# A change to a kernel

A Trainium2 kernel in raw Bass. Each change is traced through the code before it is run; then its result is given, and at the end why.

## The kernel

This version passes the check below. Parts that the changes do not touch are left out, as marked.

~~~python
from contextlib import ExitStack
import concourse.bass as bass
import numpy as np
from concourse import mybir
ALU = mybir.AluOpType
ACT = mybir.ActivationFunctionType
F32 = mybir.dt.float32
BF16 = mybir.dt.bfloat16
FP16 = mybir.dt.float16
I32 = mybir.dt.int32
AX = mybir.AxisListType
P = 128
B, C, H, W = 8, 64, 16, 16
NB = B // 2
PIX = H * W
COLS = NB * PIX
HC = COLS // 2
TILES = B * PIX // P
# ... lines 19 to 21 left out
E = 8
HD = 8
SCALES = 3
SAMPLES = 36
CG = 16
FH0, FH1, FH3 = 128, 256, 256
CAP = -(-5 * B * PIX // (4 * E))
TOPK = PIX // 2 - 1
# ... lines 30 to 48 stand in the diff
for _n, _s in enumerate(SECTIONS):
    _at = 0
    for _name, _cols in _s:
# ... lines 52 to 58 stand in the diff
        def sem(name):
            return ctx.enter_context(nc.semaphore(name))
        X = sb("X", [P, COLS])
        Y = sb("Y", [P, COLS])
        SQ = sb("SQ", [P, COLS])
        SD = sb("SD", [P, COLS])
        wconst = sb("wconst", [P, WIDTH[0]])
        wbuf = [sb(f"wbuf{i}", [P, max(w for n, w in enumerate(WIDTH) if n and n % 2 == i)]) for i in range(2)]
        wsb = [wconst if n == 0 else wbuf[n % 2] for n in range(len(SECTIONS))]
        PS = ctx.enter_context(nc.psum_tensor("PS", [P, 8 * 512], F32))
        def bank(n, cols=512):
            return PS[:, n * 512:n * 512 + cols]
        def wt(name, a=0, n=None, p0=0, p1=P):
            s, at, cols = AT[name]
            n = cols - a if n is None else n
            return wsb[s][p0:p1, at + a:at + a + n]
# ... lines 75 to 89 stand in the diff
            eng.wait_ge(dve_step, steps["dve"])
        def after_act(eng, ins):
            steps["act"] += 1
            ins.then_inc(act_step, 1)
            eng.wait_ge(act_step, steps["act"])
        def after_pool(eng, ins):
            steps["pool"] += 1
            ins.then_inc(pool_step, 1)
            eng.wait_ge(pool_step, steps["pool"])
        def ln_pe(pe, n):
            for h in range(2):
# ... lines 101 to 121 stand in the diff
            return a.rearrange("p (b r w) -> p b r w", b=2, r=H)
# ... lines 123 to 135 left out
        def tok(t):
            bh, r = t // (2 * NB), t % (2 * NB)
            return slice(C * bh, C * bh + C), slice(r * P, (r + 1) * P)
        with ExitStack() as sctx, nc.Block() as block:
# ... lines 140 to 145 left out
            VKD = sb("VKD", [P, SCALES, NB, 2, P], F32, sctx)
# ... lines 147 to 154 left out
            def _(sp):
                xv = x_dram.rearrange("(g b) c p -> g c b p", g=2)
                for g in range(2):
                    sp.dma_start(X[C * g:C * g + C, :].rearrange("c (b p) -> c b p", b=NB), xv[g]).then_inc(x_in, 16)
                for n in range(3):
                    load_weights(sp, n)
# ... lines 161 to 168 left out
                    pool.tensor_scalar(DG[:, m, :], wt("ident"), wt("dw3", m, 1), None, ALU.mult).then_inc(diag, 1)
# ... lines 170 to 379 left out
        def rank_dve(dve, PR, CMP, CMP2, RANK):
# ... lines 381 to 385 left out
            after(dve, dve.tensor_tensor(CMP2[:, :, :, :], ej, ee, ALU.is_equal))
# ... lines 387 to 422 stand in the diff
                    for i in range(4):
# ... lines 424 to 427 left out
                for q in range(2):
# ... lines 429 to 431 left out
                        mm = pe.transpose(o[0:3 * E, i * P:(i + 1) * P], CW3[:, t, :, :].rearrange("p s e -> p (s e)"), IDB[:, :])
# ... lines 433 to 463 stand in the diff
                ln_act(act, 1, "epst")
# ... lines 465 to 492 stand in the diff
                after(dve, dve.tensor_scalar(RANK[:, :, :], RANK[:, :, :], 2.0, None, ALU.is_lt))
                dve.tensor_tensor(LG[:, :, :], LG[:, :, :], RANK[:, :, :], ALU.mult).then_inc(cw_ready, 1)
# ... lines 495 to 500 left out
# ... lines 501 to 515 stand in the diff
# ... lines 516 to 518 left out
            PY = sb("PY", [P, TILES, 72], F32, sctx)
# ... lines 520 to 522 left out
            WC = sb("WC", [P, SAMPLES, TILES, 4], F32, sctx)
# ... lines 524 to 527 left out
            BC = sb("BC", [P, 2, 2048], FP16, sctx)
            OH = sb("OH", [P, 2, 2, 2048], FP16, sctx)
# ... lines 530 to 538 left out
            def _(sp):
                load_weights(sp, 4)
# ... lines 541 to 543 left out
            def _(pool):
                pool.memset(YP[:, :, :], 0.0).then_inc(y_pad, 1)
                for k in range(3):
                    pool.memset(HS3[k][:, :, :], 0.0).then_inc(h_pad, 1)
                for s in range(SAMPLES):
                    pool.wait_ge(u_ready, s + 1)
                    after_pool(pool, pool.tensor_tensor(V1[:, :, :, :], U[s % 2][:, :, 0:2, :], U[s % 2][:, :, 2:4, :], ALU.add))
                    if s >= 16 and s % 8 == 0:
                        pool.wait_ge(vt_ps, 4 * (s // 8 - 1))
                    pool.tensor_tensor(VAL[:, (s // 8) % 2, :, s % 8, :], V1[:, :, 0, :], V1[:, :, 1, :], ALU.add).then_inc(val_ready, 1)
                    steps["pool"] += 0
                    pool.wait_ge(val_ready, s + 1)
            @block.tensor
            def _(pe):
# ... lines 558 to 640 left out
                for bp in range(2):
# ... lines 642 to 650 stand in the diff
                ln_act(act, 2, "epsc")
                act.wait_ge(w_in[3], 16)
# ... lines 653 to 687 left out
            def _(dve):
# ... lines 689 to 694 left out
                dve.tensor_copy(IDH[:, :], wt("ident"))
# ... lines 696 to 735 left out
                        ins = dve.tensor_scalar(OH[:, s % 2, qh, :], BC[:, s % 2, :], wt("qidx", qh, 1), None, ALU.is_equal)
                    ins.then_inc(oh_ready, 1)
                def weigh(s):
# ... lines 739 to 741 left out
                    for half in range(2):
# ... lines 743 to 745 left out
                        ins = dve.tensor_tensor(o, src, w, ALU.mult)
                    ins.then_inc(u_ready, 1)
# ... lines 748 to 752 left out
                for bp in range(2):
# ... lines 754 to 761 stand in the diff
            JUNK = sb("JUNK", [P, 2, TILES, PIX], F32, sctx)
# ... lines 763 to 772 stand in the diff
            @block.tensor
            def _(pe):
# ... lines 775 to 784 stand in the diff
                    pe.matmul(bank(q), wt("ones"), DIAG[:, 4 * q:4 * q + 4, :], start=True, stop=True).then_inc(row_ps, 1)
                pe.wait_ge(dg2_ready, 1)
# ... lines 787 to 809 stand in the diff
                act.wait_ge(w_in[4], 16)
                for bp in range(2):
                    act.wait_ge(wm_ps, bp + 1)
# ... lines 813 to 828 stand in the diff
                    if t % 4 == 3:
                        ins.then_inc(dg_ready, 1)
                for t in range(TILES):
# ... lines 832 to 834 left out
                    ins = dve.scalar_tensor_tensor(out=JUNK[:, 1, t, :], in0=row, scalar=WCOL[:, t:t + 1],
# ... lines 836 to 841 left out
                for t in range(TILES):
                    ins = dve.tensor_scalar(DIAG2[:, t, :], wt("ident"), WSEL[:, t:t + 1], None, ALU.mult)
                ins.then_inc(dg2_ready, 1)
                after(dve, dve.tensor_tensor(X[:, :], X[:, :], Y[:, :], ALU.add))
                for bp in range(2):
                    c = slice(bp * HC, (bp + 1) * HC)
                    dve.wait_ge(hid_used, 4 * bp + 4)
                    dve.wait_ge(wm_in, bp + 1)
# ... lines 850 to 857 stand in the diff
            gbank = [4, 5, 6, 7, 0, 1, 2, 3]
            @block.sync
            def _(sp):
                load_weights(sp, 6)
            @block.tensor
            def _(pe):
                ln_pe(pe, 4)
                pe.wait_ge(ln_done, 10)
                pe.wait_ge(w_in[5], 16)
                for k in range(4):
                    for h in range(2):
                        pe.matmul(bank(gbank[2 * k + h]), wt("ssw", k * P, P), Y[:, h * HC:(h + 1) * HC],
                                  start=True, stop=True).then_inc(gate_ps, 1)
            @block.scalar
            def _(act):
                ln_act(act, 4, "epsc")
                act.wait_ge(w_in[5], 16)
                for k in range(4):
                    for h in range(2):
                        act.wait_ge(gate_ps, 2 * k + h + 1)
                        act.activation(GATES[k][:, h * HC:(h + 1) * HC], bank(gbank[2 * k + h]), ACT.Sigmoid,
                                       bias=wt("ssb", k, 1)).then_inc(gate_in, 1)
            @block.vector
            def _(dve):
# ... lines 882 to 889 left out
                dve.tensor_tensor(DG_[:, :], DG_[:, :], Y[:, :], ALU.mult)
# ... lines 891 to 898 stand in the diff
            WT = sb("WT", [E, PIX], F32, sctx)
# ... lines 900 to 902 left out
            BNT = [sb(f"BNT{i}", [P, E], F32, sctx) for i in range(2)]
# ... lines 904 to 912 left out
            def _(sp):
                load_weights(sp, 7)
# ... lines 915 to 988 left out
            def _(dve):
# ... lines 990 to 993 left out
                dve.tensor_copy(SEL2[:, :, :], wt("ident", 0, E, 0, E).rearrange("p (e o) -> p e o", o=1).broadcast_to([E, E, P]))
# ... lines 995 to 1010 left out
                for n in range(NU):
# ... lines 1012 to 1015 left out
                    dve.tensor_tensor(H2W[:, n % 2, :].rearrange("p (b n) -> p b n", b=2),
                                      H2[:, n % 2, :].rearrange("p (b n) -> p b n", b=2), w, ALU.mult).then_inc(weighted, 1)
                for h in range(2):
# ... lines 1019 to 1026 stand in the diff
            M = sb("M7", [P, 2, HC], F32, sctx)
            ACC = sb("ACC7", [P, COLS], F32, sctx)
            y_pad, pads, diag, ones_set, z_ps, z_in, r_ps, r_in, k_ps, k_used, o_ready, o_ps = (sem("s7_" + n) for n in (
# ... lines 1030 to 1033 left out
            def _(sp):
                load_weights(sp, 8)
            @block.gpsimd
            def _(pool):
                pool.memset(YP[:, :, :], 0.0).then_inc(y_pad, 1)
                for b in (ZP, OP):
                    pool.memset(b[:, :, :], 0.0).then_inc(pads, 1)
                pool.wait_ge(w_in[7], 16)
                for i, name in enumerate(("dwi", "dwo")):
                    for m in range(9):
                        pool.tensor_scalar(DGI[:, 9 * i + m, :], wt("ident"), wt(name, m, 1), None, ALU.mult).then_inc(diag, 1)
# ... lines 1045 to 1071 left out
            def _(act):
                ln_act(act, 6, "epsc")
                act.wait_ge(w_in[7], 16)
                act.wait_ge(pads, 1)
                for h in range(2):
                    act.wait_ge(z_ps, h + 1)
                    act.activation(pair(ZP, h, 2, 2), images(bank(4 + h)), ACT.Identity, bias=wt("dbi")).then_inc(z_in, 1)
                for h in range(2):
                    act.wait_ge(r_ps, h + 1)
                    act.activation(R[0:32, h * HC:(h + 1) * HC], bank(6 + h)[0:32, :], ACT.Relu, bias=wt("bred", 0, 1, 0, 32)).then_inc(r_in, 1)
            @block.vector
            def _(dve):
# ... lines 1084 to 1089 left out
                for n in range(18):
# ... lines 1091 to 1094 left out
                    dve.tensor_tensor(images(o), images(bank(n % 4)), pair(ZP, h, 1 + k // 3, 1 + k % 3), ALU.mult).then_inc(k_used, 1)
# ... lines 1096 to 1100 left out
                for h in range(2):
# ... lines 1102 to 1109 stand in the diff
            CMP2 = sb("CMP28", [P, TILES, E, E], F32, sctx)
            RANK = sb("RANK8", [P, TILES, E], F32, sctx)
            OH8 = sb("OH8", [P, TILES, E], F32, sctx)
# ... lines 1113 to 1120 stand in the diff
            MASK = sb("MASK8", [P, HC], I32, sctx)
            (g_ps, g_exp, g_sum, oh_ready, cum_ps, nm_ready, t_ps, t_in, yu_in, scale_ready, sc_ps, sc_in, hid_ps, hid_in_a, hid_in_v,
# ... lines 1123 to 1139 stand in the diff
                pe.matmul(bank(6, P), wt("tri"), oh, start=True, stop=True)
                pe.matmul(bank(7, P), wt("ones"), oh, start=True, stop=True).then_inc(cum_ps, 1)
                for k in range(2):
# ... lines 1143 to 1145 left out
                    for q in range(4):
                        for i in range(4):
                            mm = pe.transpose(bank(q)[0:E, i * P:(i + 1) * P], (OH8, RANK)[k][:, 4 * q + i, :], wt("ident"))
                        mm.then_inc(t_ps, 1)
# ... lines 1150 to 1186 stand in the diff
                act.activation(LG[:, :, :], LG[:, :, :], ACT.Exp).then_inc(g_sum, 1)
# ... lines 1188 to 1197 stand in the diff
                    act.activation(HID[:, n % 4, :], bank(2 + n % 4), ACT.Relu, bias=wt("b1_3", 2 * e + m, 1)).then_inc(hid_in_a, 1)
                for bp in range(2):
                    act.wait_ge(sc_ps, bp + 1)
                    act.activation(SCB[:, bp * HC:(bp + 1) * HC], bank(6 + bp), ACT.Copy).then_inc(sc_in, 1)
            @block.vector
            def _(dve):
                ln_dve(dve, 7, flat)
                dve.wait_ge(w_in[8], 16)
# ... lines 1206 to 1212 stand in the diff
                dve.tensor_scalar(OH8[:, :, :], RANK[:, :, :], 1.0, None, ALU.is_lt).then_inc(oh_ready, 1)
# ... lines 1214 to 1228 left out
                after(dve, dve.tensor_tensor(GATE[:, 0, :], GATE[:, 0, :], GATE[:, 1, :], ALU.mult))
                for t in range(TILES):
# ... lines 1231 to 1237 stand in the diff
                    dve.tensor_scalar(HID[:, n % 4, :], bank(2 + n % 4), wt("b1_3", 2 * e + m, 1), 0.0, ALU.add, ALU.max).then_inc(hid_in_v, 1)
# ... lines 1239 to 1252 left out
                    after(dve, dve.tensor_tensor(X[:, c], X[:, c], FIN[:, 1, :], ALU.add))
# ... lines 1254 to 1261 stand in the diff
                sp.wait_ge(stored, 32)
def pack_weights(v):
    packs = [np.zeros((P, w), np.float32) for w in WIDTH]
    def put(name, a, p0=0, at=0):
        a = np.asarray(a)
        a = a.reshape(a.shape[0], -1)
        s, c0, cols = AT[name]
        assert at + a.shape[1] <= cols, name
        packs[s][p0:p0 + a.shape[0], c0 + at:c0 + at + a.shape[1]] = a
    def twice(name, a, at=0):
        a = np.asarray(a)
        put(name, a.reshape(a.shape[0], -1), 0, at)
        put(name, a.reshape(a.shape[0], -1), 64, at)
    def diag2(name, a, at=0, width=None):
        width = width or a.shape[1]
        put(name, a, 0, at)
# ... lines 1278 to 1291 stand in the diff
    put("epsb", np.full((P, 1), 1e-3, f))
    ch = [np.array([g * 24 + j * HD + e for g in range(8) for e in range(HD)]) for j in range(3)]
# ... lines 1294 to 1302 left out
    for s, (w, b) in enumerate((("qkv_w", "qkv_b"), ("pw3_w", "pw3_b"), ("pw5_w", "pw5_b"))):
# ... lines 1304 to 1309 left out
        for j in range(3):
# ... lines 1311 to 1316 left out
            twice("pwkv", np.concatenate([m[1], m[2]], 1), ((s - 1) * 3 + j) * P)
    for s in range(SCALES):
# ... lines 1319 to 1332 stand in the diff
    for m in range(9):
# ... lines 1334 to 1339 left out
    for h in range(2):
        py = (pix // W + h * H // 2)[:, None] + (tap // 3 - 1)[None]
        px = (pix % W)[:, None] + (tap % 3 - 1)[None]
        put("pos", np.concatenate([py, px], 1).astype(f), 0, h * 72)
# ... lines 1344 to 1361 stand in the diff
    twice("wr2", v["L2_ffn_Wr"])
# ... lines 1363 to 1376 left out
    for k in range(9):
        a = np.broadcast_to(v["L3_conv_w_span"][k][:, None], (16, C))
        put("span", a, 0, k * P)
        put("span", a, 16, k * P + C)
# ... lines 1381 to 1387 stand in the diff
    for e in range(E):
# ... lines 1389 to 1400 stand in the diff
    nc = bacc.Bacc("TRN2", target_bir_lowering=False, num_devices=1)
    arrays = {"x_dram": np.ascontiguousarray(v["x"]).reshape(B, C, PIX)}
    x_dram = nc.dram_tensor("x_dram", (B, C, PIX), F32, kind="ExternalInput").ap()
    packs = []
    for n, a in enumerate(pack_weights(v)):
# ... lines 1406 to 1411 stand in the diff
~~~

## The check

Each version is built for the chip and then run in the instruction-level simulator with its race detector on. The run must end, and the outputs must be finite and agree with the reference within bounds. A version can fail by a data race, a semaphore race, a deadlock, NaN or inf, wrong values, a read of memory that it has not written, or a refusal by the build. The simulator fills memory that was never written with NaN and refuses most reads of bytes that still belong to an earlier tile.

## Change 1, to the kernel above

~~~diff
--- before.py
+++ after.py
@@ -30,19 +30,19 @@
 GSCALE = 4096.0
 BIG = 1.0e30
 SECTIONS = [
-    [("center", P), ("mean", P), ("ident", P), ("ones", P), ("half", 192), ("before", E * E), ("epsc", 1), ("epst", 1), ("epsa", 1), ("epsb", 1)],
+    [("center", P), ("mean32", 32), ("spread", 4 * P), ("ident", P), ("ones", P), ("before", E * E), ("epsc", 1), ("epst", 1), ("epsa", 1), ("epsb", 1)],
     [("wq3", 3 * P), ("bq3", 3), ("wkv", P), ("bkv", SCALES * P), ("dw5", 75), ("db5", 3), ("dw3", 27), ("db3", 3),
      ("pwq", 6 * P), ("bqq", 3), ("pwkv", 6 * P), ("proj", 3 * P), ("bproj", 1), ("vkmask", P)],
-    [("gate0", E), ("gb0", E), ("w1_0", E * FH0), ("b1_0", E), ("w2_0", E * 192), ("b2_0", 192),
+    [("gate0", 2 * E), ("gb0", E), ("w1_0", E * 2 * FH0), ("b1_0", E), ("w2_0", E * C), ("b2_0", C),
      ("sel24", E)],
     [("c1w", 9 * P), ("c1b", 1), ("c2w", 9 * 72), ("c2b", 72), ("pos", 2 * 72),
-     ("qidx", 2), ("wd", 5 * 192)],
-    [("wr1", 1), ("br1", 1), ("before1", 2 * PIX), ("w1_1", FH1), ("b1_1", 2), ("w2_1", 2 * 192), ("b2_1", 1)],
+     ("qidx", 2), ("wd", 5 * C)],
+    [("wr1", 2), ("br1", 1), ("before1", 2 * PIX), ("w1_1", 2 * FH1), ("b1_1", 2), ("w2_1", 2 * C), ("b2_1", 1)],
     [("ssw", 4 * P), ("ssb", 4)],
     [("wr2", E), ("br2", E), ("w1_2", E * P), ("w2_2", E * P), ("wo_2", E * P), ("bn1", 5 * E),
      ("bn2", 5 * E), ("bo2", P)],
     [("dwi", 9), ("dbi", 1), ("red", 32), ("bred", 1), ("span", 9 * P), ("dwo", 9), ("dbo", 1)],
-    [("gate3", E), ("gb3", E), ("tri", P), ("w1_3", E * FH3), ("b1_3", E * 2), ("w2_3", E * 2 * 192), ("b2_3", 192)],
+    [("gate3", 2 * E), ("gb3", E), ("tri", P), ("w1_3", E * FH3), ("b1_3", E * 2), ("w2_3", E * 2 * C), ("b2_3", C)],
 ]
 AT = {}
 WIDTH = []
@@ -52,7 +52,7 @@
         AT[_name] = (_n, _at, _cols)
         _at += _cols
     WIDTH.append(_at)
-def build(nc, x_dram, packs, out_dram, stages=8):
+def build(nc, x_dram, packs, out_dram):
     with ExitStack() as ctx:
         def sb(name, shape, dt=F32, where=None):
             return (where or ctx).enter_context(nc.sbuf_tensor(name, shape, dt))
@@ -75,15 +75,14 @@
         x_in = sem("x_in")
         w_in = [sem(f"w_in{n}") for n in range(len(SECTIONS))]
         stored = sem("stored")
-        ln_centered, ln_squared, ln_var, ln_sd, ln_done = (sem(n) for n in (
-            "ln_centered", "ln_squared", "ln_var", "ln_sd", "ln_done"))
+        ln_centered, ln_squared, ln_var, ln_sd, ln_rstd, ln_spread, ln_placed, ln_done = (sem(n) for n in (
+            "ln_centered", "ln_squared", "ln_var", "ln_sd", "ln_rstd", "ln_spread", "ln_placed", "ln_done"))
         dve_step = sem("dve_step")
         act_step = sem("act_step")
         pool_step = sem("pool_step")
         steps = {"dve": 0, "act": 0, "pool": 0}
         def load_weights(sp, n):
-            if n < len(SECTIONS) and n <= stages:
-                sp.dma_start(wsb[n][:, 0:WIDTH[n]], packs[n]).then_inc(w_in[n], 16)
+            sp.dma_start(wsb[n][:, 0:WIDTH[n]], packs[n]).then_inc(w_in[n], 16)
         def after(eng, ins):
             steps["dve"] += 1
             ins.then_inc(dve_step, 1)
@@ -101,21 +100,37 @@
                 pe.matmul(bank(h), wt("center"), X[:, h * HC:(h + 1) * HC], start=True, stop=True).then_inc(ln_centered, 1)
             for h in range(2):
                 pe.wait_ge(ln_squared, 2 * n + h + 1)
-                pe.matmul(bank(2 + h), wt("mean"), SQ[:, h * HC:(h + 1) * HC], start=True, stop=True).then_inc(ln_var, 1)
+                for q in range(4):
+                    mm = pe.matmul(bank(2 + h, P)[32 * q:32 * q + 32, :], wt("mean32"), SQ[:, h * HC + q * P:h * HC + (q + 1) * P],
+                                   start=True, stop=True, tile_position=(0, 32 * q))
+                mm.then_inc(ln_var, 1)
+            for h in range(2):
+                pe.wait_ge(ln_rstd, 2 * n + h + 1)
+                for q in range(4):
+                    mm = pe.matmul(bank(2 + h)[:, q * P:(q + 1) * P], wt("spread", q * P, P), SD[:, h * P:(h + 1) * P],
+                                   start=True, stop=True)
+                mm.then_inc(ln_spread, 1)
         def ln_act(act, n, eps):
             for h in range(2):
                 act.wait_ge(ln_centered, 2 * n + h + 1)
                 act.activation(SQ[:, h * HC:(h + 1) * HC], bank(h), ACT.Square).then_inc(ln_squared, 1)
             for h in range(2):
                 act.wait_ge(ln_var, 2 * n + h + 1)
-                act.activation(SD[:, h * HC:(h + 1) * HC], bank(2 + h), ACT.Sqrt, bias=wt(eps)).then_inc(ln_sd, 1)
+                act.activation(SD[:, h * P:(h + 1) * P], bank(2 + h, P), ACT.Sqrt, bias=wt(eps)).then_inc(ln_sd, 1)
         def ln_dve(dve, n, out_of):
             for h in range(2):
-                c = slice(h * HC, (h + 1) * HC)
+                o, view = out_of(h)
+                dve.wait_ge(ln_squared, 2 * n + h + 1)
+                dve.tensor_copy(o, view(bank(h))).then_inc(ln_placed, 1)
+            for h in range(2):
+                c = slice(h * P, (h + 1) * P)
                 dve.wait_ge(ln_sd, 2 * n + h + 1)
-                after(dve, dve.reciprocal(SD[:, c], SD[:, c]))
+                dve.reciprocal(SD[:, c], SD[:, c]).then_inc(ln_rstd, 1)
+            for h in range(2):
                 o, view = out_of(h)
-                dve.tensor_tensor(o, view(bank(h)), view(SD[:, c]), ALU.mult).then_inc(ln_done, 1)
+                dve.wait_ge(ln_placed, 2 * n + h + 1)
+                dve.wait_ge(ln_spread, 2 * n + h + 1)
+                dve.tensor_tensor(o, o, view(bank(2 + h)), ALU.mult).then_inc(ln_done, 1)
         def flat(h):
             return Y[:, h * HC:(h + 1) * HC], lambda a: a
         def images(a):
@@ -387,36 +402,38 @@
             after(dve, dve.tensor_tensor(CMP2[:, :, :, :], CMP2[:, :, :, :], low, ALU.mult))
             after(dve, dve.tensor_tensor(CMP[:, :, :, :], CMP[:, :, :, :], CMP2[:, :, :, :], ALU.add))
             after(dve, dve.tensor_reduce(RANK[:, :, :], CMP[:, :, :, :], AX.X, ALU.add))
-        if stages >= 2:
-          with ExitStack() as sctx, nc.Block() as block:
+        with ExitStack() as sctx, nc.Block() as block:
             LG = sb("LG", [P, TILES, E], F32, sctx)
             RED = sb("RED", [P, TILES], F32, sctx)
             CMP = sb("CMP", [P, TILES, E, E], F32, sctx)
             CMP2 = sb("CMP2", [P, TILES, E, E], F32, sctx)
             RANK = sb("RANK", [P, TILES, E], F32, sctx)
             CW3 = sb("CW3", [P, TILES, 3, E], BF16, sctx)
-            CWT = sb("CWT", [E, TILES * P], F32, sctx)
-            CWT3 = sb("CWT3", [3 * E, TILES * P], BF16, sctx)
-            SELB = sb("SELB", [3 * E, E * P], BF16, sctx)
+            CWT = sb("CWT", [P, TILES * P], F32, sctx)
+            CWT3 = sb("CWT3", [P, TILES * P], BF16, sctx)
+            SELB = sb("SELB", [P, E * P], BF16, sctx)
             IDB = sb("IDB", [P, P], BF16, sctx)
             HID = sb("HID", [P, 2, HC], F32, sctx)
-            HS = sb("HS", [P, 2, HC], F32, sctx)
+            HS = sb("HS", [P, 4, HC], F32, sctx)
             g_ps, g_exp, g_sum, cw_ready, cwt_ps, cwt_in, hid_ps, hid_in, bc_ps, hs_ready, hs_used, f0_ps, cast0, cwt3_ps = (
                 sem(n) for n in ("g_ps", "g_exp", "g_sum", "cw_ready", "cwt_ps", "cwt_in", "hid_ps", "hid_in",
                                  "bc_ps", "hs_ready", "hs_used", "f0_ps", "cast0", "cwt3_ps"))
             CH = 4
+            zeroed = sem("zeroed")
             @block.sync
             def _(sp):
                 load_weights(sp, 3)
+            @block.gpsimd
+            def _(pool):
+                pool.memset(CWT[:, :], 0.0).then_inc(zeroed, 1)
+                pool.memset(CWT3[:, :], 0.0).then_inc(zeroed, 1)
             @block.tensor
             def _(pe):
                 ln_pe(pe, 1)
                 pe.wait_ge(ln_done, 4)
                 pe.wait_ge(w_in[2], 16)
-                for t in range(TILES):
-                    pp, cc = tok(t)
-                    mm = pe.matmul(bank(4 + t // 8)[:, (t % 8) * E:(t % 8 + 1) * E], Y[pp, cc],
-                                   wt("gate0", 0, E, pp.start, pp.stop), start=True, stop=True)
+                for r in range(TILES // 2):
+                    mm = pe.matmul(bank(4)[:, r * 2 * E:(r + 1) * 2 * E], Y[:, r * P:(r + 1) * P], wt("gate0"), start=True, stop=True)
                 mm.then_inc(g_ps, 1)
                 pe.wait_ge(cw_ready, 1)
                 for q in range(4):
@@ -433,31 +450,31 @@
                     mm.then_inc(cwt3_ps, 1)
                 pe.wait_ge(cwt_in, 6)
                 def up(n):
-                    e, c = n // CH, n % CH
-                    bh, bp = c // 2, c % 2
-                    pp = slice(C * bh, C * bh + C)
-                    if n >= 2:
-                        pe.wait_ge(hid_in, n - 1)
-                        pe.wait_ge(hs_ready, n - 1)
-                    pe.matmul(bank(2 + n % 2), wt("w1_0", e * FH0, FH0, pp.start, pp.stop), Y[pp, bp * HC:(bp + 1) * HC],
+                    e, bp, bh = n // CH, (n // 2) % 2, n % 2
+                    if n >= 3:
+                        pe.wait_ge(hid_in, n - 2)
+                        pe.wait_ge(hs_ready, n - 2)
+                    pe.matmul(bank(2 + n % 3), wt("w1_0", (2 * e + bh) * FH0, FH0), Y[:, bp * HC:(bp + 1) * HC],
                               start=True, stop=True).then_inc(hid_ps, 1)
-                    pe.matmul(bank(4 + n % 2), SELB[:, e * P:(e + 1) * P], CWT3[:, c * HC:(c + 1) * HC],
+                    pe.matmul(bank(5 + n % 3), SELB[:, e * P:(e + 1) * P], CWT3[:, (2 * bh + bp) * HC:(2 * bh + bp + 1) * HC],
                               start=True, stop=True).then_inc(bc_ps, 1)
                 def down(n):
-                    e, c = n // CH, n % CH
-                    bh, bp = c // 2, c % 2
-                    pe.wait_ge(hs_ready, n + 1)
-                    pe.matmul(bank(bp), wt("w2_0", e * 192 + (C if bh == 0 else 0), P), HS[:, n % 2, :],
-                              start=(e == 0 and bh == 0), stop=False).then_inc(hs_used, 1)
+                    e, bp = n // CH, (n // 2) % 2
+                    for bh in range(2):
+                        pe.wait_ge(hs_ready, n + bh + 1)
+                        pe.matmul(bank(bp)[C * bh:C * bh + C, :], wt("w2_0", e * C, C), HS[:, (n + bh) % 4, :],
+                                  start=(e == 0), stop=False).then_inc(hs_used, 1)
                 up(0)
-                for n in range(E * CH):
-                    if n + 1 < E * CH:
-                        up(n + 1)
+                up(1)
+                for n in range(0, E * CH, 2):
+                    if n + 2 < E * CH:
+                        up(n + 2)
+                        up(n + 3)
                     down(n)
                 for bp in range(2):
                     for bh in range(2):
-                        mm = pe.matmul(bank(bp), wt("b2_0", C if bh == 0 else 0, P, 0, E), CWT[:, (2 * bh + bp) * HC:(2 * bh + bp + 1) * HC],
-                                       start=False, stop=(bh == 1))
+                        mm = pe.matmul(bank(bp)[C * bh:C * bh + C, :], wt("b2_0"), CWT[:, (2 * bh + bp) * HC:(2 * bh + bp + 1) * HC],
+                                       start=False, stop=True)
                     mm.then_inc(f0_ps, 1)
             @block.scalar
             def _(act):
@@ -465,28 +482,30 @@
                 act.wait_ge(w_in[2], 16)
                 act.wait_ge(g_exp, 1)
                 act.activation(LG[:, :, :], LG[:, :, :], ACT.Exp).then_inc(g_sum, 1)
+                act.wait_ge(zeroed, 2)
                 for q in range(4):
                     act.wait_ge(cwt_ps, q + 1)
-                    act.activation(CWT[:, q * HC:(q + 1) * HC], bank(q)[0:E, :], ACT.Copy).then_inc(cwt_in, 1)
+                    act.activation(CWT[0:E, q * HC:(q + 1) * HC], bank(q)[0:E, :], ACT.Copy).then_inc(cwt_in, 1)
                 for q in range(2):
                     act.wait_ge(cwt3_ps, q + 1)
-                    act.activation(CWT3[:, q * 1024:(q + 1) * 1024], bank(4 + q).bitcast(BF16)[0:3 * E, :], ACT.Copy).then_inc(cwt_in, 1)
+                    act.activation(CWT3[0:3 * E, q * 1024:(q + 1) * 1024], bank(4 + q).bitcast(BF16)[0:3 * E, :], ACT.Copy).then_inc(cwt_in, 1)
                 for n in range(E * CH):
                     act.wait_ge(hid_ps, n + 1)
                     if n >= 2:
                         act.wait_ge(hs_ready, n - 1)
-                    act.activation(HID[:, n % 2, :], bank(2 + n % 2), ACT.Gelu, bias=wt("b1_0", n // CH, 1)).then_inc(hid_in, 1)
+                    act.activation(HID[:, n % 2, :], bank(2 + n % 3), ACT.Gelu, bias=wt("b1_0", n // CH, 1)).then_inc(hid_in, 1)
             @block.vector
             def _(dve):
                 ln_dve(dve, 1, flat)
                 dve.wait_ge(w_in[2], 16)
-                sel = wt("sel24", 0, E, 0, 3 * E).rearrange("p (e o) -> p e o", o=1).broadcast_to([3 * E, E, P])
+                sel = wt("sel24").rearrange("p (e o) -> p e o", o=1).broadcast_to([P, E, P])
                 dve.tensor_copy(SELB[:, :].rearrange("p (e m) -> p e m", e=E), sel).then_inc(cast0, 1)
                 dve.tensor_copy(IDB[:, :], wt("ident"))
                 dve.wait_ge(g_ps, 1)
                 for bh in range(2):
                     gb = wt("gb0").rearrange("p (o e) -> p o e", o=1).broadcast_to([P, 8, E])
-                    ins = dve.tensor_tensor(LG[:, 8 * bh:8 * bh + 8, :], bank(4 + bh, 8 * E).rearrange("p (t e) -> p t e", e=E), gb, ALU.add)
+                    raw = bank(4, TILES * E).rearrange("p (r h e) -> p h r e", h=2, e=E)
+                    ins = dve.tensor_tensor(LG[:, 8 * bh:8 * bh + 8, :], raw[:, bh], gb, ALU.add)
                 after(dve, ins)
                 softmax_dve(dve, LG, RED, TILES, g_exp, 1, g_sum)
                 rank_dve(dve, LG, CMP, CMP2, RANK)
@@ -501,15 +520,14 @@
                 for n in range(E * CH):
                     dve.wait_ge(hid_in, n + 1)
                     dve.wait_ge(bc_ps, n + 1)
-                    if n >= 2:
-                        dve.wait_ge(hs_used, n - 1)
-                    dve.tensor_tensor(HS[:, n % 2, :], bank(4 + n % 2), HID[:, n % 2, :], ALU.mult).then_inc(hs_ready, 1)
+                    if n >= 4:
+                        dve.wait_ge(hs_used, n - 3)
+                    dve.tensor_tensor(HS[:, n % 4, :], bank(5 + n % 3), HID[:, n % 2, :], ALU.mult).then_inc(hs_ready, 1)
                 for bp in range(2):
                     c = slice(bp * HC, (bp + 1) * HC)
                     dve.wait_ge(f0_ps, bp + 1)
                     dve.tensor_tensor(X[:, c], bank(bp), X[:, c], ALU.add)
-        if stages >= 3:
-          with ExitStack() as sctx, nc.Block() as block:
+        with ExitStack() as sctx, nc.Block() as block:
             VTA = sb("VTA", [P, 5, TILES * P], F32, sctx)
             front = VTA[:, :, :].rearrange("p n c -> p (n c)")
             YP = front[:, 0:PROWS * PW].rearrange("p (r w) -> p r w", w=PW)
@@ -642,9 +660,9 @@
                     for ch in range(5):
                         rows = P if ch < 4 else 64
                         for bh in range(2):
-                            mm = pe.matmul(bank(2 + bp), wt("wd", ch * 192 + (C if bh == 0 else 0), P, 0, rows),
+                            mm = pe.matmul(bank(2 + bp)[C * bh:C * bh + C, :], wt("wd", ch * C, C, 0, rows),
                                            VTA[0:rows, ch, (2 * bh + bp) * HC:(2 * bh + bp + 1) * HC],
-                                           start=(ch == 0 and bh == 0), stop=(ch == 4 and bh == 1))
+                                           start=(ch == 0), stop=(ch == 4))
                     mm.then_inc(dc_ps, 1)
             @block.scalar
             def _(act):
@@ -754,8 +772,7 @@
                     c = slice(bp * HC, (bp + 1) * HC)
                     dve.wait_ge(dc_ps, bp + 1)
                     dve.scalar_tensor_tensor(out=X[:, c], in0=bank(2 + bp), scalar=0.0, in1=X[:, c], op0=ALU.max, op1=ALU.add)
-        if stages >= 4:
-          with ExitStack() as sctx, nc.Block() as block:
+        with ExitStack() as sctx, nc.Block() as block:
             WCOL = sb("WCOL", [P, TILES], F32, sctx)
             WSEL = sb("WSEL", [P, TILES], F32, sctx)
             CNT = sb("CNT", [P, 2, TILES], F32, sctx)
@@ -763,10 +780,10 @@
             DIAG = sb("DIAG", [P, TILES, P], F32, sctx)
             DIAG2 = sb("DIAG2", [P, TILES, P], F32, sctx)
             WMB = sb("WMB", [P, COLS], F32, sctx)
-            HID = sb("HID1", [P, 2, HC], F32, sctx)
+            HID = sb("HID1", [P, 4, HC], F32, sctx)
             w_ps, dg_ready, row_ps, dg2_ready, wm_ps, wm_in, hid_ps, hid_in, hid_used, f_ps = (sem("s4_" + n) for n in (
                 "w_ps", "dg_ready", "row_ps", "dg2_ready", "wm_ps", "wm_in", "hid_ps", "hid_in", "hid_used", "f_ps"))
-            UNITS = [(bh, bp, m) for bp in range(2) for bh in range(2) for m in range(2)]
+            UNITS = [(bh, bp, m) for bp in range(2) for m in range(2) for bh in range(2)]
             @block.sync
             def _(sp):
                 load_weights(sp, 5)
@@ -775,10 +792,8 @@
                 ln_pe(pe, 3)
                 pe.wait_ge(ln_done, 8)
                 pe.wait_ge(w_in[4], 16)
-                for t in range(TILES):
-                    pp, cc = tok(t)
-                    mm = pe.matmul(bank(4 + t // 8)[:, t % 8:t % 8 + 1], Y[pp, cc], wt("wr1", 0, 1, pp.start, pp.stop),
-                                   start=True, stop=True)
+                for r in range(TILES // 2):
+                    mm = pe.matmul(bank(4)[:, r * 2:(r + 1) * 2], Y[:, r * P:(r + 1) * P], wt("wr1"), start=True, stop=True)
                 mm.then_inc(w_ps, 1)
                 for q in range(4):
                     pe.wait_ge(dg_ready, q + 1)
@@ -787,23 +802,26 @@
                 for bp in range(2):
                     for bh in range(2):
                         q = 2 * bh + bp
-                        mm = pe.matmul(bank(6 + bp), wt("half", C if bh == 0 else 0, P), DIAG2[:, 4 * q:4 * q + 4, :],
-                                       start=(bh == 0), stop=(bh == 1))
+                        mm = pe.matmul(bank(6 + bp)[C * bh:C * bh + C, :], wt("ones", 0, C), DIAG2[:, 4 * q:4 * q + 4, :],
+                                       start=True, stop=True)
                     mm.then_inc(wm_ps, 1)
                 def up(n):
                     bh, bp, m = UNITS[n]
                     if n >= 2:
                         pe.wait_ge(hid_in, n - 1)
-                    pe.matmul(bank(2 + n % 2), wt("w1_1", m * P, P, C * bh, C * bh + C),
-                              Y[C * bh:C * bh + C, bp * HC:(bp + 1) * HC], start=True, stop=True).then_inc(hid_ps, 1)
+                    pe.matmul(bank(2 + n % 2), wt("w1_1", bh * FH1 + m * P, P),
+                              Y[:, bp * HC:(bp + 1) * HC], start=True, stop=True).then_inc(hid_ps, 1)
                 up(0)
-                for n, (bh, bp, m) in enumerate(UNITS):
-                    if n + 1 < len(UNITS):
-                        up(n + 1)
-                    pe.wait_ge(hid_in, n + 1)
-                    mm = pe.matmul(bank(bp), wt("w2_1", m * 192 + (C if bh == 0 else 0), P), HID[:, n % 2, :],
-                                   start=(bh == 0 and m == 0), stop=(bh == 1 and m == 1))
-                    mm.then_inc(hid_used, 1)
+                up(1)
+                for n in range(0, len(UNITS), 2):
+                    if n + 2 < len(UNITS):
+                        up(n + 2)
+                        up(n + 3)
+                    for i in range(2):
+                        bh, bp, m = UNITS[n + i]
+                        pe.wait_ge(hid_in, n + i + 1)
+                        pe.matmul(bank(bp)[C * bh:C * bh + C, :], wt("w2_1", m * C, C), HID[:, (n + i) % 4, :],
+                                  start=(m == 0), stop=(m == 1)).then_inc(hid_used, 1)
             @block.scalar
             def _(act):
                 ln_act(act, 3, "epst")
@@ -813,16 +831,17 @@
                     act.activation(WMB[:, bp * HC:(bp + 1) * HC], bank(6 + bp), ACT.Copy).then_inc(wm_in, 1)
                 for n, (bh, bp, m) in enumerate(UNITS):
                     act.wait_ge(hid_ps, n + 1)
-                    if n >= 2:
-                        act.wait_ge(hid_used, n - 1)
-                    act.activation(HID[:, n % 2, :], bank(2 + n % 2), ACT.Gelu_apprx_tanh, bias=wt("b1_1", m, 1)).then_inc(hid_in, 1)
+                    if n >= 4:
+                        act.wait_ge(hid_used, n - 3)
+                    act.activation(HID[:, n % 4, :], bank(2 + n % 2), ACT.Gelu_apprx_tanh, bias=wt("b1_1", m, 1)).then_inc(hid_in, 1)
             @block.vector
             def _(dve):
                 ln_dve(dve, 3, flat)
                 dve.wait_ge(w_in[4], 16)
                 dve.wait_ge(w_ps, 1)
                 for bh in range(2):
-                    ins = dve.tensor_scalar(WCOL[:, 8 * bh:8 * bh + 8], bank(4 + bh, 8), wt("br1"), None, ALU.add)
+                    raw = bank(4, TILES).rearrange("p (r h) -> p h r", h=2)
+                    ins = dve.tensor_scalar(WCOL[:, 8 * bh:8 * bh + 8], raw[:, bh], wt("br1"), None, ALU.add)
                 after(dve, ins)
                 for t in range(TILES):
                     ins = dve.tensor_scalar(DIAG[:, t, :], wt("ident"), WCOL[:, t:t + 1], None, ALU.mult)
@@ -850,8 +869,7 @@
                     after(dve, dve.scalar_tensor_tensor(out=SQ[:, c], in0=bank(bp), scalar=wt("b2_1"), in1=WMB[:, c],
                                                         op0=ALU.add, op1=ALU.mult))
                     dve.tensor_tensor(X[:, c], X[:, c], SQ[:, c], ALU.add)
-        if stages >= 5:
-          with ExitStack() as sctx, nc.Block() as block:
+        with ExitStack() as sctx, nc.Block() as block:
             GATES = [sb(f"GATE{k}", [P, COLS], F32, sctx) for k in range(4)]
             ST = sb("ST", [P, COLS], F32, sctx)
             gate_ps, gate_in = sem("s5_gate_ps"), sem("s5_gate_in")
@@ -891,8 +909,7 @@
                 after(dve, dve.tensor_tensor(CG_[:, :], CG_[:, :], ST[:, :], ALU.mult))
                 after(dve, dve.tensor_tensor(X[:, :], X[:, :], DG_[:, :], ALU.add))
                 dve.tensor_tensor(X[:, :], X[:, :], CG_[:, :], ALU.add)
-        if stages >= 6:
-          with ExitStack() as sctx, nc.Block() as block:
+        with ExitStack() as sctx, nc.Block() as block:
             SUM = sb("SUM", [P, PIX], F32, sctx)
             LG = sb("LG2", [P, 2, E], F32, sctx)
             RED = sb("RED2", [P, 2], F32, sctx)
@@ -1019,8 +1036,7 @@
                     c = slice(h * HC, (h + 1) * HC)
                     dve.wait_ge(f_ps, h + 1)
                     dve.tensor_tensor(X[:, c], bank(h), X[:, c], ALU.add)
-        if stages >= 7:
-          with ExitStack() as sctx, nc.Block() as block:
+        with ExitStack() as sctx, nc.Block() as block:
             YP, ZP, OP = (sb(n, [P, PROWS, PW], F32, sctx) for n in ("YP7", "ZP7", "OP7"))
             DGI = sb("DGI", [P, 18, P], F32, sctx)
             R = sb("R", [33, COLS], F32, sctx)
@@ -1102,8 +1118,7 @@
                     c = slice(h * HC, (h + 1) * HC)
                     dve.wait_ge(o_ps, h + 1)
                     dve.scalar_tensor_tensor(out=X[:, c], in0=bank(4 + h), scalar=wt("dbo"), in1=X[:, c], op0=ALU.add, op1=ALU.add)
-        if stages >= 8:
-          with ExitStack() as sctx, nc.Block() as block:
+        with ExitStack() as sctx, nc.Block() as block:
             LG = sb("LG8", [P, TILES, E], F32, sctx)
             RED = sb("RED8", [P, TILES], F32, sctx)
             CMP = sb("CMP8", [P, TILES, E, E], F32, sctx)
@@ -1113,8 +1128,8 @@
             TOT = sb("TOT", [P, 3, TILES, E], F32, sctx)
             GATE = sb("GATE8", [P, 2, TILES], F32, sctx)
             DIAG = sb("DIAG8", [P, TILES, P], F32, sctx)
-            YU = sb("YU", [C + E, TILES * P], F32, sctx)
-            OHT = sb("OHT", [E, TILES * P], F32, sctx)
+            YU = sb("YU", [P, TILES * P], F32, sctx)
+            OHT = sb("OHT", [P, TILES * P], F32, sctx)
             SCB = sb("SCB", [P, COLS], F32, sctx)
             HID = sb("HID8", [P, 4, HC], F32, sctx)
             FIN = sb("FIN", [P, 4, HC], F32, sctx)
@@ -1123,17 +1138,20 @@
              hid_used, f_ps) = (sem("s8_" + n) for n in (
                 "g_ps", "g_exp", "g_sum", "oh_ready", "cum_ps", "nm_ready", "t_ps", "t_in", "yu_in", "scale_ready", "sc_ps", "sc_in",
                 "hid_ps", "hid_in_a", "hid_in_v", "hid_used", "f_ps"))
-            UNITS = [(e, m, c) for e in range(E) for c in range(4) for m in range(2)]
+            UNITS = [(e, m, bp, bh) for e in range(E) for bp in range(2) for m in range(2) for bh in range(2)]
             NU = len(UNITS)
+            zeroed = sem("s8_zeroed")
+            @block.gpsimd
+            def _(pool):
+                pool.memset(YU[:, :], 0.0).then_inc(zeroed, 1)
+                pool.memset(OHT[:, :], 0.0).then_inc(zeroed, 1)
             @block.tensor
             def _(pe):
                 ln_pe(pe, 7)
                 pe.wait_ge(ln_done, 16)
                 pe.wait_ge(w_in[8], 16)
-                for t in range(TILES):
-                    pp, cc = tok(t)
-                    mm = pe.matmul(bank(4 + t // 8)[:, (t % 8) * E:(t % 8 + 1) * E], Y[pp, cc],
-                                   wt("gate3", 0, E, pp.start, pp.stop), start=True, stop=True)
+                for r in range(TILES // 2):
+                    mm = pe.matmul(bank(4)[:, r * 2 * E:(r + 1) * 2 * E], Y[:, r * P:(r + 1) * P], wt("gate3"), start=True, stop=True)
                 mm.then_inc(g_ps, 1)
                 pe.wait_ge(oh_ready, 1)
                 oh = OH8[:, :, :].rearrange("p t e -> p (t e)")
@@ -1150,37 +1168,40 @@
                 pe.wait_ge(t_in, 8)
                 pe.wait_ge(yu_in, 2)
                 def up(n):
-                    e, m, c = UNITS[n]
+                    e, m, bp, bh = UNITS[n]
                     if n >= 4:
                         pe.wait_ge((hid_in_a, hid_in_v)[n % 2], n // 2 - 1)
-                    pe.matmul(bank(2 + n % 4), wt("w1_3", e * FH3 + m * P, P, 0, C + E), YU[:, c * HC:(c + 1) * HC],
+                    pe.matmul(bank(2 + n % 4), wt("w1_3", e * FH3 + m * P, P), YU[:, (2 * bh + bp) * HC:(2 * bh + bp + 1) * HC],
                               start=True, stop=True).then_inc(hid_ps, 1)
                 up(0)
                 up(1)
-                for n, (e, m, c) in enumerate(UNITS):
-                    bh, bp = c // 2, c % 2
+                for n in range(0, NU, 2):
                     if n + 2 < NU:
                         up(n + 2)
-                    pe.wait_ge((hid_in_a, hid_in_v)[n % 2], n // 2 + 1)
-                    pe.matmul(bank(bp), wt("w2_3", (2 * e + m) * 192 + (C if bh == 0 else 0), P), HID[:, n % 4, :],
-                              start=(e == 0 and m == 0 and bh == 0), stop=False).then_inc(hid_used, 1)
+                        up(n + 3)
+                    for i, hid_in in enumerate((hid_in_a, hid_in_v)):
+                        e, m, bp, bh = UNITS[n + i]
+                        pe.wait_ge(hid_in, n // 2 + 1)
+                        pe.matmul(bank(bp)[C * bh:C * bh + C, :], wt("w2_3", (2 * e + m) * C, C), HID[:, (n + i) % 4, :],
+                                  start=(e == 0 and m == 0), stop=False).then_inc(hid_used, 1)
                 for bp in range(2):
                     for bh in range(2):
-                        mm = pe.matmul(bank(bp), wt("b2_3", C if bh == 0 else 0, P, 0, E),
-                                       OHT[:, (2 * bh + bp) * HC:(2 * bh + bp + 1) * HC], start=False, stop=(bh == 1))
+                        mm = pe.matmul(bank(bp)[C * bh:C * bh + C, :], wt("b2_3"),
+                                       OHT[:, (2 * bh + bp) * HC:(2 * bh + bp + 1) * HC], start=False, stop=True)
                     mm.then_inc(f_ps, 1)
                 pe.wait_ge(scale_ready, 1)
                 for bp in range(2):
                     for bh in range(2):
                         q = 2 * bh + bp
-                        mm = pe.matmul(bank(6 + bp), wt("half", C if bh == 0 else 0, P), DIAG[:, 4 * q:4 * q + 4, :],
-                                       start=(bh == 0), stop=(bh == 1))
+                        mm = pe.matmul(bank(6 + bp)[C * bh:C * bh + C, :], wt("ones", 0, C), DIAG[:, 4 * q:4 * q + 4, :],
+                                       start=True, stop=True)
                     mm.then_inc(sc_ps, 1)
             @block.scalar
             def _(act):
                 ln_act(act, 7, "epst")
                 act.wait_ge(w_in[8], 16)
                 act.wait_ge(ln_done, 16)
+                act.wait_ge(zeroed, 2)
                 for bh in range(2):
                     act.activation(YU[0:C, bh * COLS:(bh + 1) * COLS], Y[C * bh:C * bh + C, :], ACT.Copy).then_inc(yu_in, 1)
                 act.wait_ge(g_exp, 1)
@@ -1188,10 +1209,10 @@
                 for k in range(2):
                     for q in range(4):
                         act.wait_ge(t_ps, 4 * k + q + 1)
-                        o = OHT[:, q * HC:(q + 1) * HC] if k == 0 else YU[C:C + E, q * HC:(q + 1) * HC]
+                        o = OHT[0:E, q * HC:(q + 1) * HC] if k == 0 else YU[C:C + E, q * HC:(q + 1) * HC]
                         act.activation(o, bank(q)[0:E, :], ACT.Copy).then_inc(t_in, 1)
                 for n in range(0, NU, 2):
-                    e, m, c = UNITS[n]
+                    e, m, bp, bh = UNITS[n]
                     act.wait_ge(hid_ps, n + 1)
                     if n >= 4:
                         act.wait_ge(hid_used, n - 3)
@@ -1206,7 +1227,8 @@
                 dve.wait_ge(g_ps, 1)
                 for bh in range(2):
                     gb = wt("gb3").rearrange("p (o e) -> p o e", o=1).broadcast_to([P, 8, E])
-                    ins = dve.tensor_tensor(LG[:, 8 * bh:8 * bh + 8, :], bank(4 + bh, 8 * E).rearrange("p (t e) -> p t e", e=E), gb, ALU.add)
+                    raw = bank(4, TILES * E).rearrange("p (r h e) -> p h r e", h=2, e=E)
+                    ins = dve.tensor_tensor(LG[:, 8 * bh:8 * bh + 8, :], raw[:, bh], gb, ALU.add)
                 after(dve, ins)
                 softmax_dve(dve, LG, RED, TILES, g_exp, 1, g_sum)
                 rank_dve(dve, LG, CMP, CMP2, RANK)
@@ -1231,7 +1253,7 @@
                     ins = dve.tensor_scalar(DIAG[:, t, :], wt("ident"), GATE[:, 0, t:t + 1], None, ALU.mult)
                 ins.then_inc(scale_ready, 1)
                 for n in range(1, NU, 2):
-                    e, m, c = UNITS[n]
+                    e, m, bp, bh = UNITS[n]
                     dve.wait_ge(hid_ps, n + 1)
                     if n >= 4:
                         dve.wait_ge(hid_used, n - 3)
@@ -1254,8 +1276,6 @@
         with nc.Block() as block:
             @block.sync
             def _(sp):
-                for n in range(min(stages, 8) + 1):
-                    sp.wait_ge(w_in[n], 16)
                 ov = out_dram.rearrange("(g b) c p -> g c b p", g=2)
                 for g in range(2):
                     sp.dma_start(ov[g], X[C * g:C * g + C, :].rearrange("c (b p) -> c b p", b=NB)).then_inc(stored, 16)
@@ -1278,14 +1298,15 @@
         put(name, a, 64 if a.shape[0] == 64 else a.shape[0], at + width)
     def rows(name, a, at=0):
         put(name, np.broadcast_to(np.asarray(a).reshape(1, -1), (P, np.asarray(a).size)), 0, at)
-    def middle(name, a, at):
-        put(name, a, 0, at + 64)
     f = np.float32
     eye = np.eye(P, dtype=f)
     blocks = np.kron(np.eye(2, dtype=f), np.ones((C, C), f))
     put("ident", eye)
     put("center", eye - blocks / C)
-    put("mean", blocks / C)
+    put("mean32", np.kron(np.eye(2, dtype=f), np.full((C, 16), 1.0 / C, f)))
+    for q in range(4):
+        for bh in range(2):
+            put("spread", np.ones((1, C), f), 32 * q + 16 * bh, q * P + C * bh)
     put("epsc", np.full((P, 1), 1e-6, f))
     put("epst", np.full((P, 1), 1e-5, f))
     put("epsa", np.full((P, 1), 1e-15, f))
@@ -1319,14 +1340,15 @@
         diag2("proj", v["L0_conv_proj_w"][:, s * C:(s + 1) * C, 0, 0].T, s * P)
     twice("bproj", v["L0_conv_proj_b"][:, None])
     put("vkmask", np.kron(np.eye(16, dtype=f), np.ones((HD, HD), f)))
-    twice("gate0", v["L0_ffn_gate_w"])
+    diag2("gate0", v["L0_ffn_gate_w"])
     rows("gb0", v["L0_ffn_gate_b"])
     rows("before", np.tril(np.ones((E, E), f), -1))
-    twice("w1_0", v["L0_ffn_W1"].transpose(1, 0, 2))
+    for e in range(E):
+        diag2("w1_0", v["L0_ffn_W1"][e], e * 2 * FH0)
     put("b1_0", v["L0_ffn_b1"].T)
     for e in range(E):
-        middle("w2_0", v["L0_ffn_W2"][e], e * 192)
-    middle("b2_0", v["L0_ffn_b2"], 0)
+        put("w2_0", v["L0_ffn_W2"][e], 0, e * C)
+    put("b2_0", v["L0_ffn_b2"])
     put("sel24", np.tile(np.eye(E, dtype=f), (3, 1)))
     c1, c2 = v["L1_conv_w1"], v["L1_conv_w2"]
     order = np.array([(s * 2 + xy) for xy in range(2) for s in range(SAMPLES)])
@@ -1344,18 +1366,17 @@
         put("qidx", (pix + h * P)[:, None].astype(f), 0, h)
     wd = v["L1_conv_wd"].reshape(C, 4, CG, 9).transpose(1, 3, 2, 0).reshape(SAMPLES * CG, C)
     for n in range(5):
-        middle("wd", wd[n * P:(n + 1) * P], n * 192)
-    twice("wr1", v["L1_ffn_wr"])
+        put("wd", wd[n * P:(n + 1) * P], 0, n * C)
+    diag2("wr1", v["L1_ffn_wr"])
     rows("br1", v["L1_ffn_br"])
     for h in range(2):
         put("before1", (np.arange(PIX)[None] < (pix + h * P)[:, None]).astype(f), 0, h * PIX)
-    twice("w1_1", v["L1_ffn_w1"])
+    diag2("w1_1", v["L1_ffn_w1"])
     put("b1_1", v["L1_ffn_b1"].reshape(2, P).T)
     for m in range(2):
-        middle("w2_1", v["L1_ffn_w2"][m * P:(m + 1) * P], m * 192)
+        put("w2_1", v["L1_ffn_w2"][m * P:(m + 1) * P], 0, m * C)
     twice("b2_1", v["L1_ffn_b2"][:, None])
     put("ones", np.ones((P, P), f))
-    put("half", np.ones((P, C), f), 0, C)
     for k in range(4):
         diag2("ssw", v["L2_conv_weight"][k * C:(k + 1) * C].T, k * P)
         twice("ssb", v["L2_conv_bias"][k * C:(k + 1) * C, None], k)
@@ -1381,7 +1402,7 @@
         put("span", np.broadcast_to(v["L3_conv_b_span"][k:k + 1, None], (1, P)), 32, k * P)
     twice("dwo", v["L3_conv_w_out"].reshape(C, 9))
     twice("dbo", v["L3_conv_b_out"][:, None])
-    twice("gate3", v["L3_ffn_gate_w"])
+    diag2("gate3", v["L3_ffn_gate_w"])
     rows("gb3", v["L3_ffn_gate_b"])
     put("tri", np.triu(np.ones((P, P), f)))
     put("w1_3", v["L3_ffn_w1"].transpose(1, 0, 2))
@@ -1389,12 +1410,10 @@
         put("w1_3", np.full((1, FH3), -BIG, f), C + e, e * FH3)
         for m in range(2):
             put("b1_3", v["L3_ffn_b1"][e, m * P:(m + 1) * P, None], 0, 2 * e + m)
-            middle("w2_3", v["L3_ffn_w2"][e, m * P:(m + 1) * P], (2 * e + m) * 192)
-    middle("b2_3", v["L3_ffn_b2"], 0)
+            put("w2_3", v["L3_ffn_w2"][e, m * P:(m + 1) * P], 0, (2 * e + m) * C)
+    put("b2_3", v["L3_ffn_b2"])
     return packs
 def kernel(**inputs):
-    return run(8, **inputs)
-def run(stages, **inputs):
     import concourse.bacc as bacc
     from concourse.bass_utils import run_bass_kernel_spmd
     v = {k: np.asarray(a) for k, a in inputs.items()}
@@ -1406,6 +1425,6 @@
         arrays[f"pack{n}_dram"] = a
         packs.append(nc.dram_tensor(f"pack{n}_dram", a.shape, F32, kind="ExternalInput").ap())
     out = nc.dram_tensor("out_dram", (B, C, PIX), F32, kind="ExternalOutput").ap()
-    build(nc, x_dram, packs, out, stages)
+    build(nc, x_dram, packs, out)
     r = run_bass_kernel_spmd(nc, [arrays], core_ids=[0])
     return r.results[0]["out_dram"].reshape(B, C, H, W)
~~~

### Trace

**Step 1. Hunks in order.**
- SECTIONS: "mean" and "half" go. "mean32" and "spread" come. The 192-wide weights become C wide. gate0, wr1, w1_0, w1_1 and gate3 double.
- build and load_weights: the `stages` argument goes.
- LN: new semaphores ln_rstd, ln_spread, ln_placed. PE writes mean32 into quadrants of bank 2+h, then spread. DVE copies first and multiplies later.
- Stage 2: CWT, CWT3, SELB on 128 partitions, `zeroed`, HS 4 slots, hidden banks 2-4, broadcast banks 5-7, paired up/down.
- Stage 3: wd outputs go to half banks.
- Stage 4: HID1 4 slots, UNITS reordered, "ones" instead of "half", router paired.
- Stages 5 to 7: only the guard goes.
- Stage 8: YU and OHT padded and memset, UNITS reordered, pairs.
- End: w_in waits removed. Packing follows the layouts.

**Step 2. LN numerics.** mean32 is kron(eye(2), full(64×16)), so columns 0-15 average image half 0 and columns 16-31 average half 1. Quadrant q of bank 2+h holds the variance of pixel columns q*128 to q*128+127. Every one of its 128 partitions is written before `bank(2 + h, P)` is read, so SD[:, h*P:(h+1)*P] is full and finite. spread has ones at row 32q+16bh, columns q*P+C*bh and the next 63. The output at partition 64bh+i is therefore SD[32q+16bh, n], the right reciprocal for group bh. The section width 4*P holds the last write, 3*128+64+64=512.

**Step 3. LN PSUM.** Do four `start=True` matmuls in one bank damage each other? The Trainium skill's PSUM page says that first_mm clears bits and not data, over the quadrants written. Nothing accumulates here, so both the quadrant writes and the column pieces survive. Output starts at 0/32/64/96 match `tile_position=(0, 32 * q)`, and mean32 is 32 columns wide.

**Step 4. LN ordering, n=0.** PE writes banks 0 and 1. ACT squares bank 0, ln_squared=1, and DVE then copies bank 0 while ACT may read bank 1. DVE reads bank 1 only at ln_squared=2, so two readers never meet on a bank. PE overwrites bank 2 with spread only at ln_rstd 1, which follows `dve.wait_ge(ln_sd, ...)`, so after ACT read bank 2. The multiply reads o after ln_placed and bank 2+h after ln_spread. Last LN, n=7: the waits are 15 and 16, and each semaphore gains two per LN. In-place reciprocal is followed by its own increment. Could the new PE wait close a cycle? DVE's copies need only ln_squared, and the reciprocals need only ACT, so no.

**Step 5. Does Y's earlier write hit a reader?** In the printed blocks only LN writes Y, and consumers wait for ln_done 4, 8, 10 or 16. That final increment comes after the multiply. The padded outputs of stages 3 and 7 depend on a wait before ln_dve that is left out.

**Step 6. Stage 2 routing.** diag2 puts gate rows 0-63 at columns 0-7 and rows 64-127 at 8-15. Tile r gives columns 16r+8h+e. The view `"p (r h e) -> p h r e"`, then `raw[:, bh]`, fills t=8bh+r, the same token as `tok`. The 128 columns fit bank 4.

**Step 7. Stage 2 padding.** CWT rows 8-127 come from the memset, and ACT overwrites 0:8 after `act.wait_ge(zeroed, 2)`. The same holds for CWT3 rows 24 and up. PE waits cwt_in 6, which follows ACT. SELB reads all 128 rows of sel24, and the packs are np.zeros outside the data. Zero times zero is finite.

**Step 8. Stage 2 pipeline.** up(0) uses banks 2 and 5, up(1) 3 and 6, up(2) 4 and 7. up(3) reuses 2 and 5 after hid_in 1 and hs_ready 1, so unit 0 was read. At n=0, down(0) waits hs_ready 1 and 2. DVE unit 4 writes HS slot 0 after hs_used 1. Middle, n=14: up(16) and up(17) wait 14 and 15. DVE unit 14 needs hs_used 11, and down(12) already gave 14. Last, n=30: no up, down waits 31 and 32. ACT's two-slot HID waits hs_ready n-1, so unit n-2 was consumed. No cycle. Banks 4 and 5, once the CWT3 transposes, are free at cwt_in 6.

**Step 9. Accumulation.** start is true at e=0 for bp 0 and 1, once per half. bh=0 clears quadrants 0-1 and bh=1 clears 2-3, so neither loses the other's bits. The bias matmuls add with start=False. w1_0's last block ends at 7*256+256=2048, its width.

**Step 10. Stage 3.** wd has 5*C columns. Each half starts at ch=0 and stops at ch=4, where 64 rows are used on both operands. Different quadrants again.

**Step 11. Stage 4.** wr1 goes through diag2, which takes `a.shape[1]`. Would a one-dimensional router weight break it? One-dimensional vectors are packed with `[:, None]` in neighbouring lines, and this one was not, which suggests (64, 1); the reference is not printed. Columns 2r+h are read back correctly. Units 0-3 are bp=0, matching `hid_used, 4 * bp + 4`. At n=0, up(2) and up(3) wait hid_in 1 and 2. ACT unit 4 waits hid_used 1, given in that iteration. Last pair n=6 waits hid_in 7 and 8. Each half starts at m=0. "ones" columns 0:64 give DIAG2's column sums in either half.

**Step 12. Stage 8.** YU and OHT memsets precede ACT's copies by zeroed 2; PE waits t_in 8 and yu_in 2. Rows 72-127 of w1_3 and YU are zero. up(4) reuses bank 2 at hid_in_a 1, up(5) bank 3 at hid_in_v 1. Pair n waits n//2+1 on both. ACT unit 4 waits hid_used 1, DVE unit 5 waits 2. Last pair n=126 waits 64 and 64. UNITS keeps e, m as in the bias index, and start at e=0, m=0 comes once per half bank. The mask row is still C+e. Banks 6 and 7 are rewritten after scale_ready, which follows DVE's gate work.

**Step 13. Space and names.** Even weight buffer: 5472 columns before, section 8 now 3304, a gain of 8672 bytes. wconst grows 224 columns, 896 bytes; HS and HID1 grow 4096 bytes, in separate blocks. The total shrinks. Printed loads end at section 8, so the removed guard is not needed. The removed final w_in waits guarded no data of the store; printed compute waits cover sections 2 to 5, 7 and 8. Whether an omitted line still names "mean" or "half" cannot be seen.

**Step 14. Weighing.** No printed line yields a fault. The riskiest access is PE's spread write over bank 2+h, closed by `pe.wait_ge(ln_rstd, 2 * n + h + 1)`. Remaining doubt lies in omitted lines, the wr1 shape and builder acceptance of the column tile at 96. The forecast is a pass.

Verdict before the run: it passes the check (chance of passing: 84 in 100).

### Result

The version passed the check.

## Why change 1 passed

A near version failed with a data race:

~~~text
PsumBankConflict: PSUM bank conflict (core 0): Activation READ(PS) and the earlier DVE READ(PS) both use PSUM bank 0, partitions 0-31, and nothing orders them: the earlier instruction is DVE instruction #1 and engine Activation is only synchronized with DVE instructions through #0.
Prior Instruction I-492 : DVE TensorCopy wait:S[ln_centered]>=1 out=[dt.float32@Y_set:[[1024, 128], [1, 512]]] in=[dt.float32@PS_set:[[4096, 128], [1, 512]]]  update:S[ln_placed]++1
Current Instruction I-428 : ACT Activation wait:S[ln_centered]>=1 out=[dt.float32@SQ_set:[[1024, 128], [1, 512]]] in=[dt.float32@PS_set:[[4096, 128], [1, 512]], 0, 1, 0] func=ActivationFunctionType.Square  update:S[ln_squared]++1
~~~

From that version to this one:

~~~diff
--- before.py
+++ after.py
@@ -121,5 +121,5 @@
             for h in range(2):
                 o, view = out_of(h)
-                dve.wait_ge(ln_centered, 2 * n + h + 1)
+                dve.wait_ge(ln_squared, 2 * n + h + 1)
                 dve.tensor_copy(o, view(bank(h))).then_inc(ln_placed, 1)
             for h in range(2):
~~~

The delicate place is the early evacuation in `ln_dve`. The Activation engine's `Square` and the Vector engine's `tensor_copy` both read `bank(h)`, which PE fills with one `ln_centered` increment. The Trainium skill's PSUM page states the deciding rule: two engines on one bank and quadrant at once collide, even when both only read.

`dve.wait_ge(ln_squared, 2 * n + h + 1)` keeps them apart. The increment it needs is attached to `Square` itself, so the copy of bank 0 starts only after `Square` of bank 0 has completed. At n=0 the copies wait for 1 and then 2, so DVE may read bank 0 while Activation reads bank 1.

The near version differs only in that wait. With `ln_centered`, one increment released both readers. Its message names the pair: DVE TensorCopy I-492 and Activation Square I-428, both waiting for `S[ln_centered]>=1`, both on bank 0, partitions 0-31, with nothing ordering them. By the page's measurements such overlapping reads raise an error and mostly return wrong data on trn2; this kernel on a chip is not run.

PE's later spread write to `bank(2 + h)` waits for `ln_rstd`, which follows Activation's `Sqrt` read of that bank.

The trace in hindsight. Step 4 decided it: it ordered the two readers of banks 0 and 1 through `ln_squared`.

Step 12 is false in "Last pair n=126 waits 64 and 64": 8·2·2·2 gives `NU` = 64, so the last pair is n=62 and waits for 32 and 32.

Step 11 guessed the shape of the router weight for `diag2`, and step 5 left the guards of the padded outputs to omitted lines. The pass settles for this check the shape, the omitted uses of removed names and the build's acceptance of the column tile at 96. Step 14 ranked the spread write as riskiest, while the near version broke at the early copy.

To carry over. When a change adds an early PSUM copy by a second engine, check that it waits for the first reader's completion increment and not merely for the matmul's, since ScalarE and VectorE reads of one bank and quadrant also collide.
